# Rescheduling of the prologue: latent LayerNorm, first query projection and K/V weight rounding across the sync, scalar, vector and tensor queues

A Trainium2 kernel in raw Bass, reviewed for correctness before it was run.

## The reference

~~~python
import numpy as np
import jax
import jax.numpy as jnp
def _softmax(x, axis=-1):
    return jax.nn.softmax(x, axis=axis)
def _gelu(x):
    return jax.nn.gelu(x, approximate=True)
def _silu(x):
    return jax.nn.silu(x)
def _sigmoid(x):
    return jax.nn.sigmoid(x)
def _layernorm(x, axis=-1, eps=1e-05):
    m = jnp.mean(x, axis=axis, keepdims=True)
    v = jnp.var(x, axis=axis, keepdims=True)
    return (x - m) / jnp.sqrt(v + eps)
def _scatter_add(tgt, idx, src, axis=0):
    return tgt.at[idx].add(src)
def _segment_sum(src, seg, n):
    return jax.ops.segment_sum(src, seg, n)
kernel_name = 'mk_flamingo_gated_d1_seqx_r4_e6a9f2'
def setup_inputs(seed: int=0):
    np.random.seed(seed)
    _w = jnp.asarray
    def _rec_inputs():
        import jax
        import jax.numpy as jnp
        _rk = jax.random.key(seed)
        x = -0.0005207 + 1.001 * jax.random.normal(jax.random.fold_in(_rk, 1), (4, 512, 256), jnp.float32)
        _lenS = 512 - jax.random.randint(jax.random.fold_in(_rk, 7), (4,), 0, max(1, 512 // 4) + 1, jnp.int32)
        _lenS2 = 1024 - jax.random.randint(jax.random.fold_in(_rk, 8), (4,), 0, max(1, 1024 // 4) + 1, jnp.int32)
        _ctx_1024P = jax.random.normal(jax.random.fold_in(_rk, 11), (4, 16, 256), jnp.float32)
        _ctx_1024c = jax.random.dirichlet(jax.random.fold_in(_rk, 511), 0.3 * jnp.ones((16,), jnp.float32), (4, 1024))
        _ctx_1024t = jnp.einsum('bsk,bkd->bsd', _ctx_1024c, _ctx_1024P)
        _ctx_1024t = _ctx_1024t * jax.lax.rsqrt(jnp.mean(jnp.square(_ctx_1024t)) + 1e-12) * 0.953939
        ctx_1024 = -1.52775e-05 + 0.999936 * (_ctx_1024t + 0.3 * jax.random.normal(jax.random.fold_in(_rk, 611), (4, 1024, 256), jnp.float32))
        _g = jax.random.normal(jax.random.fold_in(_rk, 9001), (2, 1), jnp.float32)
        _g = jnp.sign(_g) * jnp.maximum(jnp.abs(_g), 1.0) + (_g == 0) * 1.0
        g_xattn = _g[0]
        g_ffn = _g[1]
        return (x, ctx_1024, g_xattn, g_ffn)
    x, ctx_1024, g_xattn, g_ffn = _rec_inputs()
    def _L0_xattn_setup():
        import jax, jax.numpy as jnp
        import numpy as np
        DIM = 256
        HEADS = 16
        DHEAD = 64
        INNER = HEADS * DHEAD
        EPS = 1e-05
        def layer_norm(x, g, b):
            mu = jnp.mean(x, axis=-1, keepdims=True)
            var = jnp.mean(jnp.square(x - mu), axis=-1, keepdims=True)
            return (x - mu) * jax.lax.rsqrt(var + EPS) * g + b
        def apply_rope(x, cos, sin):
            d2 = x.shape[-1] // 2
            x1, x2 = (x[..., :d2], x[..., d2:])
            return jnp.concatenate([x1 * cos - x2 * sin, x2 * cos + x1 * sin], axis=-1)
        key = jax.random.key(seed)
        ks = jax.random.split(key, 10)
        B, N, S = (8, 64, 1024)
        latents = jax.random.normal(ks[0], (B, N, DIM), dtype=jnp.float32)
        context = jax.random.normal(ks[1], (B, S, DIM), dtype=jnp.float32)
        cos = jax.random.uniform(ks[2], (S, DHEAD // 2), dtype=jnp.float32)
        sin = jax.random.uniform(ks[3], (S, DHEAD // 2), dtype=jnp.float32)
        init = lambda k, shp, fan_in: jax.random.normal(k, shp, dtype=jnp.float32) / np.sqrt(fan_in)
        return {'latents': latents, 'context': context, 'cos': cos, 'sin': sin, 'ln_lat_g': jnp.ones((DIM,), jnp.float32), 'ln_lat_b': jnp.zeros((DIM,), jnp.float32), 'ln_ctx_g': jnp.ones((DIM,), jnp.float32), 'ln_ctx_b': jnp.zeros((DIM,), jnp.float32), 'Wq': init(ks[4], (DIM, INNER), DIM), 'Wkv': init(ks[5], (DIM, 2 * INNER), DIM), 'Wo': init(ks[6], (INNER, DIM), INNER), 'bo': jnp.zeros((DIM,), jnp.float32)}
    _L0_xattn_all = _L0_xattn_setup()
    _L0_xattn_in = {k: v for k, v in _L0_xattn_all.items() if k in ('cos', 'sin', 'ln_lat_g', 'ln_lat_b', 'ln_ctx_g', 'ln_ctx_b', 'Wq', 'Wkv', 'Wo', 'bo')}
    del _L0_xattn_all
    def _L0_ffn_setup():
        import jax, jax.numpy as jnp
        import numpy as np
        B, S, D, H, E, K = (4, 512, 256, 1024, 4, 2)
        key = jax.random.key(seed)
        ks = jax.random.split(key, 7)
        s1 = 1.0 / np.sqrt(D)
        s2 = 1.0 / np.sqrt(H)
        return {'x': jax.random.normal(ks[0], (B, S, D), jnp.float32), 'w1': jax.random.uniform(ks[1], (E, D, H), jnp.float32, -s1, s1), 'b1': jax.random.uniform(ks[2], (E, H), jnp.float32, -s1, s1), 'w2': jax.random.uniform(ks[3], (E, H, D), jnp.float32, -s2, s2), 'b2': jax.random.uniform(ks[4], (E, D), jnp.float32, -s2, s2), 'wr': jax.random.uniform(ks[5], (D, E), jnp.float32, -s1, s1), 'br': jax.random.uniform(ks[6], (E,), jnp.float32, -s1, s1)}
    _L0_ffn_all = _L0_ffn_setup()
    _L0_ffn_in = {k: v for k, v in _L0_ffn_all.items() if k in ('w1', 'b1', 'w2', 'b2', 'wr', 'br')}
    del _L0_ffn_all
    return {'x': x, 'ctx_1024': ctx_1024, 'g_xattn': g_xattn, 'g_ffn': g_ffn, 'L0_xattn_cos': _L0_xattn_in['cos'], 'L0_xattn_sin': _L0_xattn_in['sin'], 'L0_xattn_ln_lat_g': _L0_xattn_in['ln_lat_g'], 'L0_xattn_ln_lat_b': _L0_xattn_in['ln_lat_b'], 'L0_xattn_ln_ctx_g': _L0_xattn_in['ln_ctx_g'], 'L0_xattn_ln_ctx_b': _L0_xattn_in['ln_ctx_b'], 'L0_xattn_Wq': _L0_xattn_in['Wq'], 'L0_xattn_Wkv': _L0_xattn_in['Wkv'], 'L0_xattn_Wo': _L0_xattn_in['Wo'], 'L0_xattn_bo': _L0_xattn_in['bo'], 'L0_ffn_w1': _L0_ffn_in['w1'], 'L0_ffn_b1': _L0_ffn_in['b1'], 'L0_ffn_w2': _L0_ffn_in['w2'], 'L0_ffn_b2': _L0_ffn_in['b2'], 'L0_ffn_wr': _L0_ffn_in['wr'], 'L0_ffn_br': _L0_ffn_in['br']}
def reference(x, ctx_1024, g_xattn, g_ffn, L0_xattn_cos, L0_xattn_sin, L0_xattn_ln_lat_g, L0_xattn_ln_lat_b, L0_xattn_ln_ctx_g, L0_xattn_ln_ctx_b, L0_xattn_Wq, L0_xattn_Wkv, L0_xattn_Wo, L0_xattn_bo, L0_ffn_w1, L0_ffn_b1, L0_ffn_w2, L0_ffn_b2, L0_ffn_wr, L0_ffn_br):
    import jax
    import jax.numpy as jnp
    def _L0_xattn_ref(latents, context, cos, sin, ln_lat_g, ln_lat_b, ln_ctx_g, ln_ctx_b, Wq, Wkv, Wo, bo):
        import jax, jax.numpy as jnp
        import numpy as np
        DIM = 256
        HEADS = 16
        DHEAD = 64
        INNER = HEADS * DHEAD
        EPS = 1e-05
        def layer_norm(x, g, b):
            mu = jnp.mean(x, axis=-1, keepdims=True)
            var = jnp.mean(jnp.square(x - mu), axis=-1, keepdims=True)
            return (x - mu) * jax.lax.rsqrt(var + EPS) * g + b
        def apply_rope(x, cos, sin):
            d2 = x.shape[-1] // 2
            x1, x2 = (x[..., :d2], x[..., d2:])
            return jnp.concatenate([x1 * cos - x2 * sin, x2 * cos + x1 * sin], axis=-1)
        b, n, _ = latents.shape
        s = context.shape[1]
        lat = layer_norm(latents, ln_lat_g, ln_lat_b)
        ctx = layer_norm(context, ln_ctx_g, ln_ctx_b)
        q = (lat @ Wq).reshape(b, n, HEADS, DHEAD).transpose(0, 2, 1, 3)
        kv = ctx @ Wkv
        k, v = jnp.split(kv, 2, axis=-1)
        k = k.reshape(b, s, HEADS, DHEAD).transpose(0, 2, 1, 3)
        v = v.reshape(b, s, HEADS, DHEAD).transpose(0, 2, 1, 3)
        k = apply_rope(k, cos[None, None], sin[None, None])
        scale = DHEAD ** (-0.5)
        attn = jnp.einsum('bhnd,bhsd->bhns', q, k) * scale
        attn = jnp.clip(attn, -11.0, 11.0)
        attn = jax.nn.softmax(attn, axis=-1)
        out = jnp.einsum('bhns,bhsd->bhnd', attn, v)
        out = out.transpose(0, 2, 1, 3).reshape(b, n, INNER)
        return out @ Wo + bo
    def _L0_ffn_ref(x, w1, b1, w2, b2, wr, br):
        import jax, jax.numpy as jnp
        import numpy as np
        B, S, D, H, E, K = (4, 512, 256, 1024, 4, 2)
        Bx, Sx, Dx = x.shape
        xf = x.reshape(-1, Dx)
        logits = xf @ wr + br
        topk_vals, topk_idx = jax.lax.top_k(logits, K)
        gates = jax.nn.softmax(topk_vals, axis=-1)
        h = jax.nn.gelu(jnp.einsum('nd,edh->enh', xf, w1) + b1[:, None, :], approximate=False)
        y = jnp.einsum('enh,ehd->end', h, w2) + b2[:, None, :]
        c = jnp.einsum('eh,ehd->ed', jax.nn.gelu(b1, approximate=False), w2) + b2
        c_sum = c.sum(axis=0)
        yt = jnp.transpose(y, (1, 0, 2))
        y_sel = jnp.take_along_axis(yt, topk_idx[:, :, None], axis=1)
        c_sel = c[topk_idx]
        out = jnp.einsum('nk,nkd->nd', gates, y_sel - c_sel + c_sum[None, None, :])
        return out.reshape(Bx, Sx, Dx)
    x = x + jnp.tanh(g_xattn[0]) * _L0_xattn_ref(_layernorm(x, axis=-1), ctx_1024, L0_xattn_cos, L0_xattn_sin, L0_xattn_ln_lat_g, L0_xattn_ln_lat_b, L0_xattn_ln_ctx_g, L0_xattn_ln_ctx_b, L0_xattn_Wq, L0_xattn_Wkv, L0_xattn_Wo, L0_xattn_bo)
    x = x + jnp.tanh(g_ffn[0]) * _L0_ffn_ref(_layernorm(x, axis=-1), L0_ffn_w1, L0_ffn_b1, L0_ffn_w2, L0_ffn_b2, L0_ffn_wr, L0_ffn_br)
    return x
_drawn_inputs = setup_inputs
def setup_inputs(seed=0):
    import zlib
    import numpy as np
    out = dict(_drawn_inputs(seed))
    spreads = {'L0_xattn_ln_lat_g': (1.0, 0.6),
     'L0_xattn_ln_lat_b': (0.0, 0.678),
     'L0_xattn_ln_ctx_g': (1.0, 0.2),
     'L0_xattn_ln_ctx_b': (0.0, 0.1),
     'L0_xattn_bo': (0.0, 0.1)}
    factors = {'L0_xattn_cos': 5.664, 'L0_xattn_sin': 5.633, 'L0_ffn_b1': 3.072, 'L0_ffn_br': 2.882}
    for name, (base, spread) in spreads.items():
        noise = np.random.default_rng([zlib.crc32(name.encode()), seed]).standard_normal(out[name].shape)
        drawn = base * np.exp(spread * noise) if base else spread * noise
        out[name] = jnp.asarray(drawn.astype(out[name].dtype))
    for name, factor in factors.items():
        out[name] = (out[name] * factor).astype(out[name].dtype)
    return out
~~~

## The kernel before

This version passed the check below.

Parts that the change does not touch are left out, as marked.

~~~python
from contextlib import ExitStack
import concourse.bass as bass
from concourse import mybir
ALU = mybir.AluOpType
ACT = mybir.ActivationFunctionType
F32 = mybir.dt.float32
F32R = mybir.dt.float32r
EPS = 1e-5
CLIP = 11.0
EXP_LOW, EXP_HIGH = 1.6701700790245659e-05, 59874.14171519782
def flamingo_kernel(nc, x, ctx_in, g_xattn, g_ffn, cos, sin, lat_g, lat_b, ctx_g, ctx_b, w_q, w_kv, w_o, b_o,
                    w_1, b_1, w_2, b_2, w_r, b_r, out):
    P = 128
    B, N, D = x.shape
    S = ctx_in.shape[1]
    INNER = w_q.shape[1]
    HALF = cos.shape[1]
    DH = 2 * HALF
    E, _, HID = w_1.shape
    KT = D // P
    UNITS = INNER // (4 * DH)
    UW = 4 * DH
    ST = S // P
    NT = N // P
    CH = 4
    STEPS = 2 * CH
    BS = UNITS * STEPS
    PAIRS = 2 * UNITS
    MT = HID // P
    assert (P, KT, ST, NT, STEPS, DH, N) == (128, 2, 8, 4, ST, 64, 512)
    with ExitStack() as stack:
        def sb(name, shape, dt=F32):
            return stack.enter_context(nc.sbuf_tensor(name, [P] + shape, dt))
        def ps(name, width):
            return stack.enter_context(nc.psum_tensor(name, [P, width], F32))
        def sem(name):
            return stack.enter_context(nc.semaphore(name))
# ... lines 38 to 108 left out
        hid = pall[:, 0:4 * N].rearrange("p (r n) -> p r n", r=4)
        sc = [ps("sc0", 2 * N), ps("sc1", 2 * N)]
        pv = ps("pv", N)
        kv = ps("kv", 2 * UW)
        tr = ps("tr", N)
        mi = ps("mi", N)
        hb = [sc[0][:, 0:N], sc[0][:, N:2 * N], kv[:], pv[:]]
        yb = [[sc[1][:, 0:N], sc[1][:, N:2 * N]], [tr[:], mi[:]]]
        ld_ctx = [sem(f"ld_ctx{i}") for i in range(4)]
        ld_x = [sem("ld_x0"), sem("ld_x1")]
# ... lines 119 to 221 left out
        QH = N // 2
        TURN = BS - ST - 5
        NORM, SCALE, LOAD = TURN - 1, TURN - 2, TURN - 4
        L_TURN = TURN + ST
        L_AGG, L_NORM = SCALE - NT - 1, SCALE
# ... lines 227 to 229 left out
        ROWS = STEPS + 1
        HALVES = 2 * B
        EARLY = (B - 1) * NT
        PIECE = 2
        PIECES = 4
        def piece_raw(piece):
            return wraw[:, (piece % 2) * 1024:(piece % 2 + 1) * 1024]
        def piece_of(piece, part):
            at = (piece // 2) * 4096 + part * 2048 + (piece % 2) * 1024
            return big[0][:, at:at + 1024]
        def half_at(u, s, last):
            return s if last and u == UNITS - 1 and s < HALVES - 2 else None
# ... lines 242 to 250 left out
                for s in range(STEPS):
                    step(B - 1, u, s, True)
        SLOTS = ST + 3
        def is_first(b, u):
            return isinstance(b, int) and b == 0 and u == 0
        def next_unit(b, u):
            return (b, u + 1) if u + 1 < UNITS else (b + 1, 0)
        def next_pair(b, p):
            return (b, p + 1) if p + 1 < PAIRS else (b + 1, 0)
        block = stack.enter_context(nc.Block())
        @block.sync
        def _(sp):
            def bcast(v):
                return v.rearrange("(a n) -> a n", a=1).to_broadcast([P, v.shape[0]])
            def load_ctx(b, t):
                wait(sp, c_tr, tile_no(b, t) - 3)
                src = ctx_in[b] if isinstance(b, int) else ctx_in[bass.ds(b, 1)].rearrange("a s d -> (a s) d")
                sp.dma_start(rows[:, t % 4, :], src[t * P:(t + 1) * P, :]).then_inc(ld_ctx[t % 4], 16)
            def load_wq(b, u):
                if isinstance(b, int) and b * UNITS + u == 1:
                    sp.wait_ge(wq_ready, 1)
                wait(sp, wo_ready, b * UNITS + u - 1)
                sp.dma_start(w_raw[:], w_q[:, u * UW:(u + 1) * UW].rearrange("(k p) n -> p k n", p=P)).then_inc(ld_wq, 16)
            def load_wo(b, u, last):
                if last and u == UNITS - 1:
                    sp.wait_ge(wo_ready, b * UNITS + u)
                else:
                    sp.wait_ge(wq_ready, b * UNITS + u + 2)
                sp.dma_start(w_raw[:], w_o[u * UW:(u + 1) * UW, :].rearrange("(q p) n -> p q n", p=P)).then_inc(ld_wo, 16)
            def q_double(b, p):
                sp.wait_ge(q_ready, pair_no(b, p) + 1)
                for h in range(2):
                    for half in range(2):
                        sp.dma_start(q_sp[half * DH:(half + 1) * DH, p % 2, h, :, :].bitcast(F32),
                                     q_pair[h * DH:(h + 1) * DH, :, :].bitcast(F32)).then_inc(q_doubled, 16)
            def k_store(b, u, t):
                sp.wait_ge(k_ready, kv_no(b, u, t) + 1)
                for l in range(2):
                    for h in range(2):
                        dst = kst[l * DH:(l + 1) * DH, u % 2, :, t * P:(t + 1) * P].rearrange("p (j h) s -> p j h s", h=2)
                        sp.dma_start(dst[:, :, h, :].bitcast(F32),
                                     k_t[h * DH:(h + 1) * DH, t % 2, l, :].rearrange("p (j s) -> p j s", j=2).bitcast(F32)
                                     ).then_inc(kst_ready[t % 2], 16)
            def load_wkv(u):
                for k in range(KT):
                    sp.dma_start(wkv_raw[:, u, k], w_kv[k * P:(k + 1) * P, :].rearrange("p (w n) -> p w n", w=2)
                                 [:, :, u * UW:(u + 1) * UW]).then_inc(ld_w[u], 16)
            def before():
                load_ctx(0, 0)
                load_ctx(0, 1)
                load_wkv(0)
                load_ctx(0, 2)
                sp.dma_start(cosb[:], cos.rearrange("(t p) c -> p t c", p=P)).then_inc(ld_rope, 16)
                sp.dma_start(sinb[:, :, 1, :], sin.rearrange("(t p) c -> p t c", p=P)).then_inc(ld_rope, 16)
                load_ctx(0, 3)
                sp.dma_start(xacc[:, 0:NT, :], x[0].rearrange("(a p) d -> p a d", p=P)).then_inc(ld_x[0], 16)
                load_wq(0, 0)
                for u in range(1, UNITS):
                    load_wkv(u)
                    load_ctx(0, 3 + u)
                for t in range(3 + UNITS, ST):
                    load_ctx(0, t)
                for t in range(ST - 1):
                    if t == 4:
                        q_double(0, 0)
                    k_store(0, 0, t)
                sp.dma_start(gates2[:, 0:1], bcast(g_xattn)).then_inc(ld_small, 16)
                sp.dma_start(gates2[:, 1:2], bcast(g_ffn)).then_inc(ld_small, 16)
                sp.dma_start(brb[:], bcast(b_r)).then_inc(ld_small, 16)
                with nc.allow_non_contiguous_dma(reason="small vectors of the experts"):
                    sp.dma_start(b1t[:], b_1.rearrange("e (m p) -> p (e m)", p=P)).then_inc(ld_small, 16)
                    sp.dma_start(wrt[:], w_r.rearrange("(k p) e -> p k e", p=P)).then_inc(ld_small, 16)
                for t in range(1, B):
                    sp.dma_start(xacc[:, t * NT:(t + 1) * NT, :], x[t].rearrange("(a p) d -> p a d", p=P)).then_inc(ld_x[1], 16)
            def step(b, u, s, last):
                if s == 0:
                    nb, nu = next_unit(b, u)
                    if not (last and u == UNITS - 1):
                        load_wq(nb, nu)
                if s == 4:
                    load_wo(b, u, last)
                i, p = u * STEPS + s, u * 2 + s // CH
                if s % CH == 2 and not (last and p == PAIRS - 1):
                    q_double(*next_pair(b, p))
                if s == 0:
                    k_store(b, u, ST - 1)
                elif not (last and u == UNITS - 1):
                    k_store(*next_unit(b, u), s - 1)
                if not last and 0 <= i - LOAD < ST:
                    load_ctx(b + 1, i - LOAD)
                if last and i == STEPS:
                    sp.wait_ge(c_ready, B * ST)
                    sp.dma_start(bo_b, bcast(b_o)).then_inc(ld_bo, 16)
                if last and u == UNITS - 1:
                    for piece, at in enumerate((1, 1, 4, 5)):
                        if s == at:
                            load_piece(piece)
            def load_piece(piece):
                sp.wait_ge(pv_done, (B - 1) * BS + BS - STEPS)
                wait(sp, p_ready, piece - 1)
                sp.dma_start(piece_raw(piece).rearrange("p (k n) -> p k n", k=(1, 4)[piece // 2]),
                             (w_1[0], w_2[0])[piece // 2].rearrange("(a k p) n -> a p k n", a=2, p=P)[piece % 2]
                             ).then_inc(ld_p[piece % 2], 16)
            def load_expert(e, half):
                view = (w_1[e].rearrange("(k p) n -> p k n", p=P), w_2[e].rearrange("(m p) n -> p m n", p=P))[half]
                sp.dma_start(wraw[:, half * 2048:(half + 1) * 2048].rearrange("p (k n) -> p k n", k=view.shape[1]),
                             view).then_inc(f_ldw[half], 16)
            attention(sp, before, step)
            sp.wait_ge(p_ready, PIECES)
            load_expert(1, 0)
            sp.wait_ge(pv_done, B * BS)
            load_expert(1, 1)
            sp.wait_ge(rec_done, B * PAIRS)
            sp.dma_start(b2b, b_2.rearrange("(a e) n -> a e n", a=1).to_broadcast([P, E, D])).then_inc(ld_b2, 16)
            for e in range(2, E):
                for half in range(2):
                    sp.wait_ge(w_ready[half], e - 1)
                    load_expert(e, half)
            for t in range(NT):
                sp.wait_ge(fin, t + 1)
                sp.dma_start(out[t].rearrange("(a p) d -> p a d", p=P), xacc[:, t * NT:(t + 1) * NT, :]).then_inc(stored, 16)
            sp.wait_ge(stored, 16 * NT)
        @block.gpsimd
        def _(pool):
            g = nc.gpsimd
            def ctx_scale(b, t):
                pool.wait_ge(c_ag, tile_no(b, t) + 1)
# ... lines 378 to 484 left out
        def _(act):
# ... lines 486 to 501 left out
            def ctx_affine(b, t, bank, high=True):
                act.wait_ge(c_tr, tile_no(b, t) + 1)
                wait(act, c_ready, tile_no(b, t))
                for dst in ((ctx_t[:, 0, :, t * P:(t + 1) * P], c_aff) if high else (c_aff,)):
                    for k in range(KT):
                        last = a.activation(dst[:, k, :], bank[:, k * P:(k + 1) * P], ACT.Identity,
                                            scale=affine[:, 2, k:k + 1], bias=affine[:, 3, k:k + 1])
                last.then_inc(c_affd, 1)
            def lat_affine(b, hf, bank):
                act.wait_ge(l_tr, b * 2 + hf + 1)
                wait(act, l_ready, b * 2 + hf)
                for dst in (lat_t[:, 0, :, hf * QH:(hf + 1) * QH], l_aff):
                    for k in range(KT):
                        last = a.activation(dst[:, k, :], bank[:, k * QH:(k + 1) * QH], ACT.Identity,
                                            scale=affine[:, 0, k:k + 1], bias=affine[:, 1, k:k + 1])
                last.then_inc(l_affd, 1)
            def o_round(b, p):
                act.wait_ge(o_norm, pair_no(b, p) + 1)
                a.activation(o_sp[:, 0, p % 2, :], recip[:], ACT.Copy).then_inc(o_high, 1)
            def wkv_round(u):
                act.wait_ge(ld_w[u], 16 * KT)
                for w in range(2):
                    last = a.activation(wkv[:, 0, :, w * INNER + u * UW:w * INNER + (u + 1) * UW], wkv_raw[:, u, :, w, :],
                                        ACT.Copy)
                last.then_inc(wkv_h, 1)
            def wq_round(b, u):
                act.wait_ge(ld_wq, (b * UNITS + u + 1) * 16)
                a.activation(wq[:, 0], w_raw[:], ACT.Copy).then_inc(wq_high, 1)
            def wo_round(b, u):
                act.wait_ge(ld_wo, (b * UNITS + u + 1) * 16)
                a.activation(wo[:, 0], w_raw[:], ACT.Copy).then_inc(wo_high, 1)
            def q_round(b, p):
                act.wait_ge(q_mm, pair_no(b, p) + 1)
                wait(act, q_doubled, pair_no(b, p) * 64)
                a.activation(q_pair[:, 0, :], mi[:], ACT.Copy).then_inc(q_high, 1)
            def exps(b, u, s, h):
                act.wait_ge(sc_ready[h], step_no(b, u, s) + 1)
                c, q = s % CH, pair_no(b, u * 2 + s // CH)
                wait(act, summed[h], q * 4 + (-2, -1, 1, 1)[c])
                a.activation(prob[:, s % 2, h, :], sc[h][:], ACT.Exp, scale=DH ** -0.5).then_inc(exp_done[h], 1)
            def x_out(hf):
                act.wait_ge(f_tr, hf + 1)
                wait(act, f_xready, hf)
                wait(act, f_lmm, hf)
                t, sl = hf // 2, slice((hf % 2) * QH, (hf % 2 + 1) * QH)
                src = tr[:].rearrange("p (k n) -> p k n", k=KT)
                a.activation(x_t[:, t, 0, :, sl], src, ACT.Copy)
                a.activation(xt_raw, src, ACT.Copy).then_inc(f_raw, 1)
            def piece_round(piece):
                act.wait_ge(ld_p[piece % 2], 16 * (piece // 2 + 1))
                a.activation(piece_of(piece, 0), piece_raw(piece), ACT.Copy).then_inc(p_high, 1)
            def before():
                for i, v in enumerate((lat_g, lat_b, ctx_g, ctx_b)):
                    act.dma_start(affine_raw[i * KT:(i + 1) * KT, :], v.rearrange("(k p) -> k p", p=P)).then_inc(ld_aff, 16)
                act.wait_ge(aff_turned, 1)
                a.activation(affine[:].rearrange("p v k -> p (v k)"), mi[:, 0:4 * KT], ACT.Copy).then_inc(aff_ready, 1)
                act.wait_ge(aff_ready, 1)
                for t in range(SLOTS):
                    if 0 <= t - 3 < ST:
                        kv_evac(0, 0, t - 3)
                    if 0 <= t - 4 < ST - 1:
                        k_split(0, 0, t - 4)
                    if 0 <= t - 1 < ST:
                        ctx_affine(0, t - 1, sc[0][:, ((t - 1) % 2) * N:((t - 1) % 2 + 1) * N], high=False)
                    if t == 4:
                        wq_round(0, 0)
                    if t in (5, 6):
                        lat_affine(0, t - 5, sc[1][:, (t - 5) * N:(t - 4) * N])
                    if t == 7:
                        q_round(0, 0)
                    if t in (1, 3, 5, 7):
                        wkv_round(t // 2)
            def step(b, u, s, last):
                i = u * STEPS + s
                p, c = u * 2 + s // CH, s % CH
                make = not (last and u == UNITS - 1)
                exps(b, u, s, 0)
                exps(b, u, s, 1)
                if make:
                    kv_evac(*next_unit(b, u), s)
                if s == 0:
                    k_split(b, u, ST - 1)
                elif make:
                    k_split(*next_unit(b, u), s - 1)
                if c == 1 and not (is_first(b, u) and s == 1):
                    o_round(*((b, p - 1) if p else (b - 1, PAIRS - 1)))
                if s == 3 and make:
                    wq_round(*next_unit(b, u))
                if s == 7:
                    wo_round(b, u)
                if is_first(b, u) and s == 4:
                    act.wait_ge(ld_small, 16 * 5)
                    a.activation(gates2[:, 2:4], gates2[:, 0:2], ACT.Tanh).then_inc(tanh_ready, 1)
                if not last and 0 <= i - TURN < ST:
                    ctx_affine(b + 1, i - TURN, tr)
                if not last and 0 <= i - L_TURN < 2:
                    lat_affine(b + 1, i - L_TURN, tr)
                if c == 1 and not (last and p == PAIRS - 1):
                    q_round(*next_pair(b, p))
                if half_at(u, s, last) is not None:
                    x_out(s)
                if last and u == UNITS - 1 and PIECE <= s < PIECE + PIECES:
                    piece_round(s - PIECE)
            attention(act, before, step)
            def gelu(n, e, m):
                act.wait_ge(h_mm, n + 1)
                if not (isinstance(n, int) and n < 4):
                    act.wait_ge(h_ready, n - 3)
                a.activation(hid[:, m % 4, :], hb[m % 4], ACT.Gelu, bias=b1t[:, e * MT + m:e * MT + m + 1]).then_inc(h_act, 1)
            a.activation(gb[:], b1t[:], ACT.Gelu).then_inc(gb_done, 1)
            for n in range(B * MT):
                gelu(n, 0, n % MT)
                if n == 1:
                    o_round(B - 1, PAIRS - 1)
                if n == 6:
                    x_out(HALVES - 2)
                if n == 7:
                    x_out(HALVES - 1)
                if n == MT + 4:
                    act.wait_ge(f_diff, 1)
                    a.activation(f_tmp, f_logit, ACT.Exp).then_inc(f_exp, 1)
            for e in range(1, E):
                with act.Fori(0, B) as t:
                    for m in range(MT):
                        gelu(t * MT + (e * B * MT + m), e, m)
        @block.vector
        def _(dve):
            v = nc.vector
            def ctx_stats(b, t):
                dve.wait_ge(ld_ctx[t % 4], b * (16 * ST // 4) + 16 * (t // 4 + 1))
                v.bn_stats(c_bn[:, t % 4, :], rows[:, t % 4, :]).then_inc(c_st, 1)
            def ctx_aggregate(b, t):
                v.bn_aggr(c_mv[:, t % 4, :], c_bn[:, t % 4, :]).then_inc(c_ag, 1)
            def ctx_norm(b, t):
                dve.wait_ge(c_rstd, tile_no(b, t) + 1)
# ... lines 637 to 659 left out
            def lat_norm(b, t):
                dve.wait_ge(l_scale, b + 1)
                row = xacc[:, t, :] if isinstance(b, int) else xacc[:, bass.ds(b * NT + t, 1), :].rearrange("p a d -> p (a d)")
                v.tensor_scalar(lat_r[:, t, :], row, l_mv[:, t, 0:1], l_rs[:, 0, t:t + 1],
                                ALU.subtract, ALU.mult).then_inc(l_norm, 1)
            def lat_low(b, hf):
                dve.wait_ge(l_affd, b * 2 + hf + 1)
                sl = slice(hf * QH, (hf + 1) * QH)
                v.tensor_tensor(lat_t[:, 1, :, sl], l_aff[:], lat_t[:, 0, :, sl].bitcast(F32),
                                ALU.subtract).then_inc(l_ready, 1)
            def wkv_low(u):
                dve.wait_ge(wkv_h, u + 1)
                for w in range(2):
# ... lines 673 to 686 left out
                dve.wait_ge(exp_done[h], step_no(b, u, s) + 1)
                v.tensor_scalar(prob[:, s % 2, h, :], prob[:, s % 2, h, :], EXP_LOW, EXP_HIGH,
                                ALU.max, ALU.min).then_inc(clamped[h], 1)
            def sums(b, u, s, h):
                c, q = s % CH, pair_no(b, u * 2 + s // CH)
                if c == 0:
                    return
                dve.wait_ge(clamped[h], step_no(b, u, s) + 1)
                if c == 1:
                    wait(dve, den_ready, q)
                    v.tensor_tensor(acc[:, h, :], prob[:, 0, h, :], prob[:, 1, h, :], ALU.add).then_inc(summed[h], 1)
                else:
                    dve.wait_ge(summed[h], q * 4 + c - 1)
                    v.tensor_tensor(acc[:, h, :], acc[:, h, :], prob[:, s % 2, h, :], ALU.add).then_inc(summed[h], 1)
            def fold(b, p, h):
                dve.wait_ge(summed[h], pair_no(b, p) * 4 + 3)
                v.tensor_tensor(acc[:, h, 0:N], acc[:, h, 0:N], acc[:, h, N:2 * N], ALU.add).then_inc(summed[h], 1)
            def reciprocals(b, p):
                dve.wait_ge(den_ready, pair_no(b, p) + 1)
                v.reciprocal(recip[:], mi[:]).then_inc(rec_done, 1)
            def normalise(b, p):
                dve.wait_ge(pv_done, (pair_no(b, p) + 1) * CH)
                dve.wait_ge(rec_done, pair_no(b, p) + 1)
                v.tensor_tensor(recip[:], pv[:], recip[:], ALU.mult).then_inc(o_norm, 1)
            def o_low(b, p):
                dve.wait_ge(o_high, pair_no(b, p) + 1)
                v.tensor_tensor(o_sp[:, 1, p % 2, :], recip[:], o_sp[:, 0, p % 2, :].bitcast(F32),
                                ALU.subtract).then_inc(o_ready, 1)
            def residual(b, u, hf):
                dve.wait_ge(wo_mm, (b * UNITS + u) * 2 + hf + 1)
                if isinstance(b, int):
                    dst = xacc[:, b * NT + 2 * hf:b * NT + 2 * hf + 2, :]
                else:
                    dst = xacc[:, bass.ds(b * NT + 2 * hf, 2), :]
                v.scalar_tensor_tensor(dst, mi[:].rearrange("p (a d) -> p a d", a=2), tgate, dst,
                                       ALU.mult, ALU.add).then_inc(wo_out, 1)
            def before():
                for t in range(SLOTS):
                    if t < ST:
                        ctx_stats(0, t)
                        dve.wait_ge(c_st, t + 1)
                        ctx_aggregate(0, t)
                    if 0 <= t - 1 < ST:
                        ctx_norm(0, t - 1)
                    if t == 2:
                        wkv_low(0)
                        dve.wait_ge(ld_rope, 16 * 2)
                        v.tensor_scalar(sinb[:, :, 0, :], sinb[:, :, 1, :], -1.0, None, ALU.mult).then_inc(const, 1)
                        dve.wait_ge(const, 6)
                    if 0 <= t - 2 < ST:
                        ctx_split(t - 2)
                    if t == 2:
                        for i in range(NT):
                            lat_stats(0, i)
                            dve.wait_ge(l_st, i + 1)
                            lat_aggregate(0, i)
                    if 0 <= t - 3 < ST:
                        rot_cos(0, 0, t - 3)
                    if 0 <= t - 4 < ST - 1:
                        k_low(t - 4)
                    if t == 4:
                        for i in range(NT):
                            lat_norm(0, i)
                    if t in (6, 7):
                        lat_low(0, t - 6)
                    if t == 8:
                        q_low(0, 0)
                    if t in (4, 6, 8):
                        wkv_low((t - 2) // 2)
            def step(b, u, s, last):
                i = u * STEPS + s
                p = u * 2 + s // CH
                c = s % CH
                make = not (last and u == UNITS - 1)
                last_pair = (b, p - 1) if p else (b - 1, PAIRS - 1)
                has_last = not (is_first(b, u) and s < CH)
                if c == 2 and not (last and p == PAIRS - 1):
                    q_low(*next_pair(b, p))
                if c == 1 and has_last:
                    normalise(*last_pair)
                if is_first(b, u) and s == STEPS - 1:
                    dve.wait_ge(tanh_ready, 1)
                ct, lt = i - SCALE, i - L_AGG
                if not last and 0 <= ct < ST:
                    dve.wait_ge(c_st, tile_no(b + 1, ct) + 1)
                if not last and 0 <= lt < NT:
                    dve.wait_ge(l_st, (b + 1) * NT + lt + 1)
                early = last and 0 <= i - ROWS - 1 < EARLY
                if early:
                    dve.wait_ge(f_stat, i - ROWS)
                clamp(b, u, s, 0)
                if early:
                    rows_aggregate(i - ROWS - 1)
                if not last and 0 <= ct < ST:
                    ctx_aggregate(b + 1, ct)
                if not last and 0 <= lt < NT:
                    lat_aggregate(b + 1, lt)
                clamp(b, u, s, 1)
                if make:
                    rot_cos(*next_unit(b, u), s)
                if not last and 0 <= i - TURN - 1 < ST:
                    ctx_low(b + 1, i - TURN - 1)
                if not last and 0 <= i - L_TURN - 1 < 2:
                    lat_low(b + 1, i - L_TURN - 1)
                sums(b, u, s, 0)
                if s in (2, 3) and not is_first(b, u):
                    residual(*((b, u - 1) if u else (b - 1, UNITS - 1)), s - 2)
                sums(b, u, s, 1)
                if c == CH - 1:
                    fold(b, p, 0)
                    fold(b, p, 1)
                if c == 0 and has_last:
                    reciprocals(*last_pair)
                if c == 1 and has_last:
                    o_low(*last_pair)
                if not last:
                    if 0 <= ct + 1 < ST:
                        ctx_stats(b + 1, ct + 1)
                    if 0 <= i - NORM < ST:
                        ctx_norm(b + 1, i - NORM)
                    if 0 <= lt + 1 < NT:
                        lat_stats(b + 1, lt + 1)
                    if 0 <= i - L_NORM < NT:
                        lat_norm(b + 1, i - L_NORM)
                if last and 0 <= i - ROWS < B * NT:
                    rows_bias(i - ROWS)
                if last and 0 <= i - ROWS < EARLY:
                    rows_stats(i - ROWS)
                if last and 0 <= i + 1 - (BS - STEPS) < HALVES - 2:
                    rows_norm(i + 1 - (BS - STEPS))
                if last and i == BS - 1:
                    logits(0, EARLY, kv)
# ... lines 819 to 853 left out
            R = B * NT
# ... lines 855 to 962 left out
        def _(pe):
# ... lines 964 to 968 left out
            def ctx_turn(b, t, bank):
# ... lines 970 to 972 left out
                last.then_inc(c_tr, 1)
            def lat_turn(b, hf, bank):
                pe.wait_ge(l_norm, b * NT + 2 * hf + 2)
                for i in range(2):
# ... lines 977 to 1001 left out
            def score(b, u, s, h):
                c, j, p = s % CH, s // CH, u * 2 + s // CH
                if h == 0:
                    for i in range(2):
                        pe.wait_ge(kst_ready[i], b * (BS // 2 * 64) + (u * CH + c + 1) * 64)
                if c == 0 and h == 0:
                    pe.wait_ge(q_doubled, pair_no(b, p) * 64 + 64)
                wait(pe, exp_done[h], step_no(b, u, s))
                for i in range(2):
                    t = 2 * c + i
                    for l in range(2):
                        last = mm(sc[h][:, i * N:(i + 1) * N], kst[:, u % 2, 2 * j + h, t * P:(t + 1) * P],
                                  q_sp[:, j, h, l, :], start=l == 0, stop=l == 1)
                last.then_inc(sc_ready[h], 1)
            def values(b, u, s):
                c, j, p = s % CH, s // CH, u * 2 + s // CH
                if c == 0:
                    wait(pe, o_norm, pair_no(b, p))
                for h in range(2):
                    pe.wait_ge(clamped[h], step_no(b, u, s) + 1)
                for i in range(2):
                    for h in range(2):
                        last = mm(pv[h * DH:(h + 1) * DH, :], val[:, u % 2, 2 * c + i, (2 * j + h) * DH:(2 * j + h + 1) * DH],
                                  prob[:, s % 2, h, i * N:(i + 1) * N], start=c == 0 and i == 0, stop=c == CH - 1 and i == 1)
                last.then_inc(pv_done, 1)
            def denominators(b, p):
                for h in range(2):
                    pe.wait_ge(summed[h], (pair_no(b, p) + 1) * 4)
                    last = mm(mi[h * DH:(h + 1) * DH, :], ones[:], acc[:, h, 0:N], start=True, stop=True)
                last.then_inc(den_ready, 1)
            def project(b, u, hf):
                pe.wait_ge(o_ready, pair_no(b, 2 * u + 1) + 1)
                pe.wait_ge(wo_ready, b * UNITS + u + 1)
                for i in range(2):
                    for j in range(2):
                        last = three(mi[:, i * D:(i + 1) * D], lambda l: o_sp[:, l, j, (2 * hf + i) * P:(2 * hf + i + 1) * P],
                                     lambda l: wo[:, l, j, :], j == 0, j == 1)
                last.then_inc(wo_mm, 1)
            def x_turn(hf):
                pe.wait_ge(f_norm, 2 * hf + 2)
                for i in range(2):
                    for k in range(KT):
                        last = nc.tensor.transpose(tr[:, k * QH + i * P:k * QH + (i + 1) * P],
                                                   f_rows[:, (2 * hf + i) % 4, k * P:(k + 1) * P], ident[:])
                last.then_inc(f_tr, 1)
            def router(hf, bank, at):
                pe.wait_ge(f_raw, hf + 1)
                for i in range(2):
                    for k in range(KT):
                        last = mm(bank[:, (at + i) * E:(at + i + 1) * E], xt_raw[:, k, i * P:(i + 1) * P], wrt[:, k, :],
                                  start=k == 0, stop=k == KT - 1)
                last.then_inc(f_lmm, 1)
            def before():
                pe.wait_ge(const, 5)
                pe.wait_ge(ld_aff, 16 * 4)
                nc.tensor.transpose(mi[:, 0:4 * KT], affine_raw, ident[0:4 * KT, 0:4 * KT]).then_inc(aff_turned, 1)
                for t in range(SLOTS):
                    if 0 <= t - 3 < ST:
                        pe.wait_ge(wkv_ready, 1)
                        kv_make(0, 0, t - 3)
                    if 0 <= t - 4 < ST - 1:
                        k_turn(0, 0, t - 4)
                    if 0 <= t - 1 < ST:
                        wait(pe, c_affd, t - 2)
                        ctx_turn(0, t - 1, sc[0][:, ((t - 1) % 2) * N:((t - 1) % 2 + 1) * N])
                    if t in (5, 6):
                        lat_turn(0, t - 5, sc[1][:, (t - 5) * N:(t - 4) * N])
                    if t == 7:
                        q_make(0, 0)
                pe.wait_ge(wkv_ready, UNITS)
            def step(b, u, s, last):
                i = u * STEPS + s
                p, c = u * 2 + s // CH, s % CH
                make = not (last and u == UNITS - 1)
                nb, nu = next_unit(b, u)
                score(b, u, s, 0)
                score(b, u, s, 1)
                if half_at(u, s - 1, last) is not None and s:
                    router(s - 1, kv, 2 * (s - 1))
                if half_at(u, s, last) is not None and s:
                    x_turn(s)
                turned = not last and 0 <= i - TURN - 1 < ST + 2
                if make and turned:
                    kv_make(nb, nu, s)
                if s == 0 or make:
                    if turned and i - TURN - 1 < ST:
                        pe.wait_ge(c_affd, tile_no(b + 1, i - TURN - 1) + 1)
                    elif turned:
                        pe.wait_ge(l_affd, 2 * (b + 1) + i - L_TURN)
                    k_turn(*((nb, nu, s - 1) if s else (b, u, ST - 1)))
                if make and not turned:
                    kv_make(nb, nu, s)
                if c == 0 and not (is_first(b, u) and s == 0):
                    pe.wait_ge(q_ready, pair_no(b, p) + 1)
                    wait(pe, wo_out, (b * UNITS + u) * 2 - (2 if s == 0 else 0))
                    denominators(*((b, p - 1) if p else (b - 1, PAIRS - 1)))
                if s in (2, 3) and not is_first(b, u):
                    pe.wait_ge(q_ready, pair_no(b, p + 1) + 1)
                    wait(pe, wo_out, (b * UNITS + u) * 2 + s - 4)
                    project(*((b, u - 1) if u else (b - 1, UNITS - 1)), s - 2)
                if not (is_first(b, u) and s == 0):
                    values(*((b, u, s - 1) if s else (b, u - 1, STEPS - 1) if u else (b - 1, UNITS - 1, STEPS - 1)))
                if c == 1 and not (last and p == PAIRS - 1):
                    wait(pe, rec_done, pair_no(b, p))
                    q_make(*next_pair(b, p))
                if not last and TURN <= i < L_TURN + 2:
                    pe.wait_ge(k_out, kv_no(nb, nu, s - 1) + 1 if s else kv_no(b, u, ST - 1) + 1)
                    if i < L_TURN:
                        ctx_turn(b + 1, i - TURN, tr)
                    else:
                        lat_turn(b + 1, i - L_TURN, tr)
                if half_at(u, s, last) == 0:
                    pe.wait_ge(k_out, B * BS)
                    pe.wait_ge(kv_out, B * BS)
                    x_turn(0)
            attention(pe, before, step)
            values(B - 1, UNITS - 1, STEPS - 1)
            w1v = [big[i][:, 0:4096].rearrange("p (l k n) -> p l k n", l=2, k=KT) for i in range(2)]
            w2v = [big[i][:, 4096:8192].rearrange("p (l m n) -> p l m n", l=2, m=MT) for i in range(2)]
            def hidden(n, e, t, m):
                wait(pe, h_act, n - 3)
                if isinstance(t, int) and n == 3:
                    pe.wait_ge(o_norm, B * PAIRS)
                x_at = x_t[:, t] if isinstance(t, int) else x_t[:, bass.ds(t, 1)].rearrange("p a l k n -> p (a l) k n")
                for k in range(KT):
                    last = three(hb[m % 4], lambda l: w1v[e % 2][:, l, k, m * P:(m + 1) * P], lambda l: x_at[:, l, k, :],
                                 k == 0, k == KT - 1)
                last.then_inc(h_mm, 1)
            def outputs(n, e, t, m, parity):
                pe.wait_ge(h_ready, n + 1)
                if m == 0:
# ... lines 1133 to 1192 left out
INPUTS = ["x", "ctx_1024", "g_xattn", "g_ffn", "L0_xattn_cos", "L0_xattn_sin", "L0_xattn_ln_lat_g", "L0_xattn_ln_lat_b",
          "L0_xattn_ln_ctx_g", "L0_xattn_ln_ctx_b", "L0_xattn_Wq", "L0_xattn_Wkv", "L0_xattn_Wo", "L0_xattn_bo",
          "L0_ffn_w1", "L0_ffn_b1", "L0_ffn_w2", "L0_ffn_b2", "L0_ffn_wr", "L0_ffn_br"]
def kernel(**inputs):
# ... lines 1197 to 1201 left out
    for name in INPUTS:
        value = np.ascontiguousarray(inputs[name])
        arrays[f"in_{name}"] = value
        args.append(nc.dram_tensor(f"in_{name}", value.shape, mybir.dt.from_np(value.dtype), kind="ExternalInput").ap())
    shape = inputs["x"].shape
    args.append(nc.dram_tensor("out", shape, F32, kind="ExternalOutput").ap())
# ... lines 1208 to 1210 left out
~~~

## The change

The change gets the first query pair ready one prologue slot sooner. Both halves of the latents are transposed and put through the affine in slot 5, and both low parts are taken in slot 6. The query projection and its rounding move to slot 6, the low part of the query to slot 7, and the query doubling on the sync queue moves ahead of the fourth K store. The rounding of the last two K/V weight units moves later to make room.

~~~diff
--- before.py
+++ after.py
@@ -310,9 +310,9 @@
                     load_ctx(0, 3 + u)
                 for t in range(3 + UNITS, ST):
                     load_ctx(0, t)
                 for t in range(ST - 1):
-                    if t == 4:
+                    if t == 3:
                         q_double(0, 0)
                     k_store(0, 0, t)
                 sp.dma_start(gates2[:, 0:1], bcast(g_xattn)).then_inc(ld_small, 16)
                 sp.dma_start(gates2[:, 1:2], bcast(g_ffn)).then_inc(ld_small, 16)
@@ -564,14 +564,16 @@
                     if 0 <= t - 1 < ST:
                         ctx_affine(0, t - 1, sc[0][:, ((t - 1) % 2) * N:((t - 1) % 2 + 1) * N], high=False)
                     if t == 4:
                         wq_round(0, 0)
-                    if t in (5, 6):
-                        lat_affine(0, t - 5, sc[1][:, (t - 5) * N:(t - 4) * N])
-                    if t == 7:
+                    if t == 5:
+                        for hf in range(2):
+                            lat_affine(0, hf, sc[1][:, hf * N:(hf + 1) * N])
+                    if t == 6:
                         q_round(0, 0)
-                    if t in (1, 3, 5, 7):
-                        wkv_round(t // 2)
+                    for u, at in enumerate((1, 3, 7, 8)):
+                        if t == at:
+                            wkv_round(u)
             def step(b, u, s, last):
                 i = u * STEPS + s
                 p, c = u * 2 + s // CH, s % CH
                 make = not (last and u == UNITS - 1)
@@ -746,14 +748,16 @@
                         k_low(t - 4)
                     if t == 4:
                         for i in range(NT):
                             lat_norm(0, i)
-                    if t in (6, 7):
-                        lat_low(0, t - 6)
-                    if t == 8:
+                    if t == 6:
+                        lat_low(0, 0)
+                        lat_low(0, 1)
+                    if t == 7:
                         q_low(0, 0)
-                    if t in (4, 6, 8):
-                        wkv_low((t - 2) // 2)
+                    for u, at in enumerate((4, 8, 9)):
+                        if t == at:
+                            wkv_low(u + 1)
             def step(b, u, s, last):
                 i = u * STEPS + s
                 p = u * 2 + s // CH
                 c = s % CH
@@ -1063,11 +1067,12 @@
                         k_turn(0, 0, t - 4)
                     if 0 <= t - 1 < ST:
                         wait(pe, c_affd, t - 2)
                         ctx_turn(0, t - 1, sc[0][:, ((t - 1) % 2) * N:((t - 1) % 2 + 1) * N])
-                    if t in (5, 6):
-                        lat_turn(0, t - 5, sc[1][:, (t - 5) * N:(t - 4) * N])
-                    if t == 7:
+                    if t == 5:
+                        for hf in range(2):
+                            lat_turn(0, hf, sc[1][:, hf * N:(hf + 1) * N])
+                    if t == 6:
                         q_make(0, 0)
                 pe.wait_ge(wkv_ready, UNITS)
             def step(b, u, s, last):
                 i = u * STEPS + s
~~~

## The check

The check is the build for the chip, then a run in the instruction-level simulator with its race detector on. The run must end, and the outputs must be finite and agree with the reference within bounds. The ways it can end:

A. it passes
B. a data race: two accesses to the same memory (SBUF, PSUM or DRAM) that nothing orders, a PSUM bank conflict among them
C. a semaphore race: a wait that different increments can meet, or an increment or clear that is not ordered with a wait and can change what the wait sees
D. deadlock or hang: instructions wait on each other for ever, whether the build finds the cycle, the simulator stops, or the run times out
E. NaN or inf turns up in an output or on the way
F. wrong values: finite, but they differ from the reference by more than the check allows
G. a read of memory that was never written or still holds another tile's data, or an access out of bounds
H. the build refuses the kernel: no space, an operand or instruction that the hardware rules do not allow, or a check of the builder such as low-precision accumulation
I. the chip stops the program with an error

## The review, before the run

The change only reorders the queues inside four of the `before()` functions. The semaphores and their targets stay the same. The main risk is therefore a wait whose producer now sits behind something that the waiting queue has yet to issue. By the Trainium skill's page "PSUM — Partial Sum Buffer", the ScalarE and VectorE queues are strict FIFO, so a blocked wait holds everything behind it.

**Latent affine, `l_aff` (least trusted).** `l_aff` is a single buffer. `lat_affine(0, 1)` guards it with `wait(act, l_ready, b * 2 + hf)`, which is `l_ready >= 1`. The only visible increment of `l_ready` is in `lat_low`, on the vector queue.

- ACT slot 5 now issues `kv_evac(2)`, `k_split(1)`, `ctx_affine(4)`, `lat_affine(0, 0)`, then `lat_affine(0, 1)`. The last one needs `lat_low(0, 0)` to have finished.
- DVE issues `lat_low(0, 0)` in slot 6, after `ctx_stats(6)`, `ctx_norm(5)`, `ctx_split(4)`, `rot_cos(0, 0, 3)` and `k_low(2)`.
- `k_low(t - 4)` at t = 6 is tile 2. It forms the low part of K tile 2, so it needs the high part from ACT's `k_split(0, 0, 2)`.
- `k_split(0, 0, t - 4)` for tile 2 is in ACT slot 6, behind the blocked `lat_affine(0, 1)`.

The cycle is: ACT `lat_affine(0, 1)` → DVE `lat_low(0, 0)` → DVE `k_low(2)` → ACT `k_split(0, 0, 2)` → ACT `lat_affine(0, 1)`. `l_ready` stays at 0 while ACT wants 1.

The old order had no such loop. `lat_affine(0, 1)` stood in ACT slot 6, after `k_split(2)` of the same slot, so `k_low(2)` and then `lat_low(0, 0)` could proceed.

The bodies of `k_split` and `k_low` are not shown. However, both run over the same tile range in the same slots, and a low part is a difference from the rounded high part. `rot_cos(3)` may add a second edge of the same kind if it reads what `kv_evac(3)` writes in ACT slot 6.

No other queue can break the loop. PE can issue both `lat_turn` calls, because `l_norm` reaches 4 in DVE slot 4. It then stops at `q_make` or at later K work. SP waits in `k_store(0, 0, 2)` for `k_ready`.

**Other places, each supposing the loop were absent:**

- `ctx_affine(0, 4)` in ACT slot 5 needs `c_ready >= 4`, from `ctx_split(3)` in DVE slot 5. Safe.
- The two latent halves use `sc[1][:, hf * N:(hf + 1) * N]`, so they have separate banks. The context turns use `sc[0]`. No bank is shared.
- `q_make` in PE slot 6 needs both latent halves, `q_round` follows `k_split(2)` in ACT slot 6, and `q_low` is in DVE slot 7. That order is consistent.
- `mi` was used for the affine transpose and drained before `aff_ready`, long before `q_make`. Safe.
- SP `q_double(0, 0)` before `k_store(3)` waits for `q_low` in DVE slot 7. Before it, DVE needs `k_low(3)`, whose `k_t` slot was freed by `k_store(1)`. Safe.
- `wkv_round` at slots 1, 3, 7, 8 feeds `wkv_low` at 2, 4, 8, 9. All four units are still rounded, and `pe.wait_ge(wkv_ready, UNITS)` is unchanged.
- Increment totals for `l_affd`, `l_ready`, `q_high`, `q_doubled` and `wkv_h` are unchanged, so the later thresholds still match.
- Shapes, dtypes, tile bounds and arithmetic are untouched. Nothing new is read before it is written, because every producer wait is kept.

The build should accept the program, since every instruction is one that existed before. The simulator should then stop in the prologue with ACT, DVE, PE and SP all waiting.

Chances: A 6%, B 1.5%, C 0.5%, D 90%, E 0.5%, F 0.5%, G 0.5%, H 0.3%, I 0.2%.

Forecast: D

## The result

The version deadlocked.

~~~text
DeadlockException: Deadlock detected!
simulate(): machine quiescent with 19 timeline(s) still parked — deadlock:
  core 0 I-1529: parked on SemWait { wait: SyncWait { sync_type: semaphore, id: 137, ant_name: Some("l_ready"), wait_mode: sem_ge_imm, wait_value: Some(1), wait_reg: None }, receive_overhead_ns: 8 }
  core 0 I-1530: parked on DeviceAcquire { device: Engine { engine: Activation, component: WAIT_STAGE }, role: OTHER, parts: DeviceParts { mask: 65535, mode: 0 } }
  core 0 I-1531: parked on DeviceAcquire { device: Engine { engine: Activation, component: WAIT_STAGE }, role: OTHER, parts: DeviceParts { mask: 65535, mode: 0 } }
  core 0 I-1532: parked on DeviceAcquire { device: Engine { engine: Activation, component: WAIT_STAGE }, role: OTHER, parts: DeviceParts { mask: 65535, mode: 0 } }
  core 0 I-1534: parked on DeviceAcquire { device: Engine { engine: Activation, component: WAIT_STAGE }, role: OTHER, parts: DeviceParts { mask: 65535, mode: 0 } }
  core 0 I-3350: parked on SemWait { wait: SyncWait { sync_type: semaphore, id: 143, ant_name: Some("kraw_out"), wait_mode: sem_ge_imm, wait_value: Some(4), wait_reg: None }, receive_overhead_ns: 7 }
  core 0 I-3352: parked on DeviceAcquire { device: Engine { engine: DVE, component: WAIT_STAGE }, role: OTHER, parts: DeviceParts { mask: 65535, mode: 0 } }
  core 0 I-3354: parked on DeviceAcquire { device: Engine { engine: DVE, component: WAIT_STAGE }, role: OTHER, parts: DeviceParts { mask: 65535, mode: 0 } }
  core 0 I-3356: parked on DeviceAcquire { device: Engine { engine: DVE, component: WAIT_STAGE }, role: OTHER, parts: DeviceParts { mask: 65535, mode: 0 } }
  core 0 I-3358: parked on DeviceAcquire { device: Engine { engine: DVE, component: WAIT_STAGE }, role: OTHER, parts: DeviceParts { mask: 65535, mode: 0 } }
  core 0 I-3360: parked on DeviceAcquire { device: Engine { engine: DVE, component: WAIT_STAGE }, role: OTHER, parts: DeviceParts { mask: 65535, mode: 0 } }
  core 0 I-3362: parked on DeviceAcquire { device: Engine { engine: DVE, component: WAIT_STAGE }, role: OTHER, parts: DeviceParts { mask: 65535, mode: 0 } }
  core 0 I-3364: parked on DeviceAcquire { device: Engine { engine: DVE, component: WAIT_STAGE }, role: OTHER, parts: DeviceParts { mask: 65535, mode: 0 } }
  core 0 I-3366: parked on DeviceAcquire { device: Engine { engine: DVE, component: WAIT_STAGE }, role: OTHER, parts: DeviceParts { mask: 65535, mode: 0 } }
[cut]
~~~

## The repair

A later version passed the same check. Against the failing version:

~~~diff
--- before.py
+++ after.py
@@ -743,21 +743,20 @@
                             dve.wait_ge(l_st, i + 1)
                             lat_aggregate(0, i)
                     if 0 <= t - 3 < ST:
                         rot_cos(0, 0, t - 3)
                     if 0 <= t - 4 < ST - 1:
                         k_low(t - 4)
                     if t == 4:
                         for i in range(NT):
                             lat_norm(0, i)
-                    if t == 6:
-                        lat_low(0, 0)
-                        lat_low(0, 1)
+                    if t in (5, 6):
+                        lat_low(0, t - 5)
                     if t == 7:
                         q_low(0, 0)
                     for u, at in enumerate((4, 8, 9)):
                         if t == at:
                             wkv_low(u + 1)
             def step(b, u, s, last):
                 i = u * STEPS + s
                 p = u * 2 + s // CH
                 c = s % CH
~~~

## Why

The fault is a mismatch between two queues. The scalar queue moved the second latent half from slot 6 to slot 5. The vector queue left the low part of the first half in slot 6.

Scalar queue in code order (each loop trip `t` is one slot):

- Slot 5: `kv_evac(0, 0, 2)`, `k_split(0, 0, 1)`, `ctx_affine(0, 4, ...)`, `lat_affine(0, 0, ...)`, `lat_affine(0, 1, ...)`.
- Slot 6: `kv_evac(0, 0, 3)`, `k_split(0, 0, 2)` and the rest.

Vector queue in code order:

- Slot 5: it ends without any `lat_low`.
- Slot 6: `ctx_stats(0, 6)`, `ctx_aggregate(0, 6)`, `ctx_norm(0, 5)`, `ctx_split(4)`, `rot_cos(0, 0, 3)`, `k_low(2)`, then `lat_low(0, 0)` and `lat_low(0, 1)`.

The scalar wait can be counted out. `wait(act, l_ready, b * 2 + hf)` with b = 0 and hf = 1 asks for `l_ready` to reach 1. The tool shows that wait: `l_ready`, `wait_value: Some(1)`. The only increment shown is at the end of `lat_low`, and the first one is `lat_low(0, 0)` in vector slot 6.

The other parked wait in the printed part is `kraw_out`, `wait_value: Some(4)`, with DVE wait-stage entries queued after it. One increment per K/V tile makes 4 the fourth tile, number 3. Before `lat_affine(0, 1, ...)` the scalar queue has issued `kv_evac` for tiles 0, 1 and 2 only, which leaves the count at 3. The fourth is `kv_evac(0, 0, 3)`, behind the blocked instruction. On the vector side, K/V tile 3 is first handled by `rot_cos(0, 0, 3)`, which stands before `lat_low(0, 0)`.

The cycle is then: `lat_affine(0, 1, ...)` waits for `lat_low(0, 0)`. That sits behind `rot_cos(0, 0, 3)`, which waits for `kv_evac(0, 0, 3)`. That sits behind `lat_affine(0, 1, ...)`. Both queues run in order, so neither moves.

In the version before, `lat_affine(0, 1, ...)` ran at t = 6, after `kv_evac(0, 0, 3)` and `k_split(0, 0, 2)`. The vector queue could pass its tile-3 work and reach `lat_low(0, 0)`.

The repair replaces the pair at `if t == 6:` with `if t in (5, 6):` and `lat_low(0, t - 5)`. Now `lat_low(0, 0)` closes vector slot 5, behind `rot_cos(0, 0, 2)` and `k_low(1)`. Their scalar counterparts, `kv_evac(0, 0, 2)` and `k_split(0, 0, 1)`, stand before both latent affines in scalar slot 5. So `l_ready` reaches 1 without anything from scalar slot 6.

`lat_low(0, 1)` stays in slot 6. Its own wait asks for the second affine, which `lat_low(0, 0)` in slot 5 has released.

This cures the order and does not merely quiet the check. The `l_ready` wait is kept, and it still protects `l_aff`, the single buffer that both `lat_affine` calls write and `lat_low` reads. Dropping the wait would instead leave that reuse unordered (not run).

The other edits have no part in the fault: `q_double` at t = 3, the slots of `wkv_round` and `wkv_low`, `q_make`, `q_round` and `q_low`, and the paired `lat_turn`. The repair leaves them all as they were and the check passed. The paired `lat_affine` calls also stay: they are one half of the mismatch, and the repair fixed the other half.

The bodies of `rot_cos`, `kv_evac`, `k_low` and `k_split` are left out. That `kraw_out` is raised once per tile by `kv_evac` and awaited in `rot_cos` is therefore inferred from the name and the value 4. Whether `k_low(2)` would have closed a second loop is not settled, since the vector queue appears to have stopped before it. The list of parked timelines is cut, so it does not show where the tensor and sync queues stood.

## On a chip

Yes: two in-order engine queues would wait on semaphores that can never reach their values, so the run would hang until the execution timeout. This rests on the wait and increment lines of the code and on the Trainium skill's page "Debugging Trainium Hangs", which names an unsatisfiable set of semaphore waits as a cause of kernel hangs; no chip run is shown.

## The review in hindsight

The forecast was right. The deciding step was to list scalar slot 5 and vector slot 6 in code order against the one-buffer guard: "`l_ready` stays at 0 while ACT wants 1". The tool shows exactly that wait.

The weak spot is the choice of middle link, though the review's edge is not shown to be wrong. The review made `k_low(2)` waiting for `k_split(0, 0, 2)` the main edge and kept the other in reserve: "`rot_cos(3)` may add a second edge of the same kind". The parked wait is `kraw_out` at 4, which fits tile 3 and `rot_cos(0, 0, 3)`. The review's own list puts that call before `k_low(2)` in the slot, so the earlier candidate should have come first. With the bodies left out neither edge could be proved. Either one, if it exists, closes a loop, because both calls stand before `lat_low(0, 0)`.

The closing line that the tensor and sync queues would also be waiting is not confirmed by the part of the message that is printed.

## What to carry to other kernels

When a call that reuses a single buffer is moved earlier in one engine's queue, find the call on the other engine that releases the buffer. Then list everything standing before that release in its own queue. If any of it needs work that the first engine issues only after the moved call, the two in-order queues deadlock. Where two such calls are brought together on the producer's side, check that the first release stands in the consumer's queue before anything that needs the producer's later work. The passing repair did this by moving the first release into the same slot.
